# A change to a kernel

A Trainium2 kernel in raw Bass. Each change is traced through the code before it is run; then its result is given, and at the end why.

## The inputs

From the reference program:

~~~python
kernel_name = 'mk_pixart_seq_d4_seqx_r8_2205f4'
~~~

The reference program's inputs, by name, type and shape:

~~~text
x: float32 [32, 128, 128]
cond_1024: float32 [32, 128]
ctx_1024: float32 [32, 77, 128]
mask_BxS2_bf1: bool [32, 77]
mask_SxS_bk0: bool [128, 128]
L0_xcond_adaLN_W: float32 [128, 1152]
L0_xcond_adaLN_b: float32 [1152]
L0_xcond_norm1_w: float32 [128]
L0_xcond_qkv_W: float32 [128, 384]
L0_xcond_attn_out_W: float32 [128, 128]
L0_xcond_normc_w: float32 [128]
L0_xcond_cq_W: float32 [128, 128]
L0_xcond_ck_W: float32 [128, 128]
L0_xcond_cv_W: float32 [128, 128]
L0_xcond_co_W: float32 [128, 128]
L0_xcond_norm2_w: float32 [128]
L0_xcond_mlp_W1: float32 [128, 512]
L0_xcond_mlp_b1: float32 [512]
L0_xcond_mlp_W2: float32 [512, 128]
L0_xcond_mlp_b2: float32 [128]
L1_xcond_ln_gamma: float32 [128]
L1_xcond_ln_beta: float32 [128]
L1_xcond_Wq: float32 [128, 128]
L1_xcond_Wk: float32 [128, 128]
L1_xcond_Wv: float32 [128, 128]
L1_xcond_router_W: float32 [384, 3]
L1_xcond_router_b: float32 [3]
L1_xcond_e_w1: float32 [3, 384, 256]
L1_xcond_e_b1: float32 [3, 256]
L1_xcond_e_w2: float32 [3, 256, 128]
L1_xcond_e_b2: float32 [3, 128]
L1_xcond_gate_w1: float32 [384, 128]
L1_xcond_gate_b1: float32 [128]
L1_xcond_gate_w2: float32 [128, 128]
L1_xcond_gate_b2: float32 [128]
L1_xcond_out_w: float32 [128, 128]
L1_xcond_out_b: float32 [128]
L2_xcond_Wq: float32 [128, 128]
L2_xcond_bq: float32 [128]
L2_xcond_Wkv: float32 [128, 256]
L2_xcond_bkv: float32 [256]
L2_xcond_Wp: float32 [128, 128]
L2_xcond_bp: float32 [128]
L2_xcond_Wss_q: float32 [128, 256]
L2_xcond_bss_q: float32 [256]
L2_xcond_Wss_kv: float32 [128, 256]
L2_xcond_bss_kv: float32 [256]
L3_xcond_ln1_g: float32 [128]
L3_xcond_ln1_b: float32 [128]
L3_xcond_aff1_w: float32 [128, 256]
L3_xcond_aff1_b: float32 [256]
L3_xcond_ln2_g: float32 [128]
L3_xcond_ln2_b: float32 [128]
L3_xcond_aff2_w: float32 [128, 256]
L3_xcond_aff2_b: float32 [256]
L3_xcond_sa_qw: float32 [128, 128]
L3_xcond_sa_qb: float32 [128]
L3_xcond_sa_kw: float32 [128, 128]
L3_xcond_sa_kb: float32 [128]
L3_xcond_sa_vw: float32 [128, 128]
L3_xcond_sa_vb: float32 [128]
L3_xcond_sa_ow: float32 [128, 128]
L3_xcond_sa_ob: float32 [128]
L3_xcond_ca_qw: float32 [128, 128]
L3_xcond_ca_qb: float32 [128]
L3_xcond_ca_kw: float32 [128, 128]
L3_xcond_ca_kb: float32 [128]
L3_xcond_ca_vw: float32 [128, 128]
L3_xcond_ca_vb: float32 [128]
L3_xcond_ca_ow: float32 [128, 128]
L3_xcond_ca_ob: float32 [128]
L3_xcond_ffn_w1: float32 [128, 512]
L3_xcond_ffn_b1: float32 [512]
L3_xcond_ffn_w2: float32 [512, 128]
L3_xcond_ffn_b2: float32 [128]
~~~

## The kernel

This version passes the check below. Parts that the changes do not touch are left out, as marked.

~~~python
from contextlib import ExitStack
import numpy as np
import concourse.bass as bass
from concourse import mybir
F32 = mybir.dt.float32
F32R = mybir.dt.float32r
BF16 = mybir.dt.bfloat16
U8 = mybir.dt.uint8
U32 = mybir.dt.uint32
ALU = mybir.AluOpType
ACT = mybir.ActivationFunctionType
AX_X = mybir.AxisListType.X
B, S, D = 32, 128, 128
NH, HD = 16, 8
NG, NJ, TILE = 4, 4, 32
SK = 77
NE, RH, DFF = 3, 256, 512
# ... lines 18 to 21 left out
QUAD = 4
# ... lines 23 to 44 left out
NB = B // QUAD
NQ = 5 * NB
# ... lines 47 to 51 left out
PHASES = [(0, 2 * NB), (2 * NB, NQ)]
TAIL = 2 * NB + 2
class Waits:
    def __init__(self, engine):
        self.engine, self.met = engine, {}
    def wait_ge(self, sem, value):
        if value > self.met.get(id(sem), 0):
            self.engine.wait_ge(sem, value)
            self.met[id(sem)] = value
class Layer:
    def __init__(self, name, first, nk, mask):
        self.name, self.first, self.nk, self.mask = name, first, nk, mask
# ... lines 64 to 68 left out
def layer_of(q):
    return LAYERS[q // NB]
class Norm:
    def __init__(self, index, k, slot, kind, q):
        self.index, self.k, self.slot, self.kind, self.q, self.c = index, k, slot, kind, q, q % NB
        self.family = int(kind in ("l2k", "l0m", "l3f"))
        self.n = SK if kind == "l2k" else S
        self.cols = QUAD * self.n
def norms():
    found = []
    for phase, (lo, hi) in enumerate(PHASES):
# ... lines 80 to 89 left out
    for i, (_, slot, kind, q) in enumerate(found):
        family = int(kind in ("l2k", "l0m", "l3f"))
# ... lines 92 to 94 left out
NORMS = norms()
NORM_OF = {(it.kind, it.q): it for it in NORMS}
NORM_AT = [{it.slot: it for it in NORMS if (it.q >= 2 * NB) == bool(phase)} for phase in range(2)]
# ... lines 98 to 100 left out
def slots_of(it):
    n, (lo, hi) = it.index - A_NORMS, (4 * q for q in PHASES[it.q >= 2 * NB])
# ... lines 103 to 107 left out
    if last < lo + 3 or it.slot > hi:
        at = [last] * QUAD
    elif it.family:
        at = [last - 2 if it.kind == "l2k" else last - 1, last - 1, last, last]
    elif last < 4 * NB:
        at = [last - 1, last - 1, last, last]
    else:
        at = [last - 2, last, last, last]
# ... lines 116 to 124 left out
DVE_SETUP = ["mask_f", "live4", "live32", "cos0", "sin0", "dead_bc", "l0mod0", "l0A0",
# ... lines 126 to 129 left out
DVE_AT = {name: k + 1 for k, name in enumerate(DVE_SETUP)}
# ... lines 131 to 139 left out
def build(nc, a, out_x):
    with ExitStack() as ctx:
# ... lines 142 to 145 left out
        def sem(name):
            return ctx.enter_context(nc.semaphore(name))
# ... lines 148 to 153 left out
        for group in (EARLY, LATE):
            at = 0
# ... lines 156 to 159 left out
        for p, items in PACKS:
            at = 0
# ... lines 162 to 173 left out
        neg_qk, neg_kq = sb("neg_qk", [128, NG, S], BF16), sb("neg_kq", [128, NG, S], BF16)
        ident_bf, ones_bf = sb("ident_bf", [128, 128], BF16), sb("ones_bf", [128, 128], BF16)
# ... lines 176 to 182 left out
        live_bc = sb("live_bc", [128, B])
# ... lines 184 to 203 left out
        q_ring = [sb(f"q_ring{i}", [128, NJ, 2 * S]) for i in range(PAIRS)]
        k_ring = [sb(f"k_ring{i}", [128, NJ, 2 * S]) for i in range(PAIRS)]
        kblk_r = [sb(f"kblk_r{i}", [128, NJ * S], F32R) for i in range(2)]
        VCOLS = QUAD * NH * TILE
        v = sb("v", [128, 2 * VCOLS + TILE])
        negmax = [sb(f"negmax{i}", [128, NG, QUAD * NJ]) for i in range(2)]
        nblk = [sb(f"nblk{i}", [128, NJ * S], BF16) for i in range(2)]
        max_parts = sb("max_parts", [128, NG, 2, QUAD * NJ], BF16)
# ... lines 212 to 216 left out
        scores = psum("scores", [128, NG, 512])
        row_scores = psum("row_scores", [128, 2, 512])
        quad_bank, av_bank = psum("quads", [128, 512]), psum("weighed", [128, 512])
        banks = [scores[:, j, :] for j in range(NG)] + [row_scores[:, j, :] for j in range(2)] + [quad_bank[:, :], av_bank[:, :]]
        weighed_cols, max_cols = slice(0, 2 * S), slice(2 * S, 3 * S)
        ld = {key: sem("ld_" + key) for key in ["mask_qk", "mask_kv", "ctx", "neg_row", "rows", "gate_rows"]
# ... lines 223 to 225 left out
        stored, gates_stored = sem("stored"), sem("gates_stored")
        def L(name):
            return ld[pack_of[name]]
        dve_setup, pe_setup, act_setup, pool_setup, pool_zeroed = (sem(s) for s in ("dve_setup", "pe_setup", "act_setup", "pool_setup", "pool_zeroed"))
        ln_bn, ln_stats, ln_log, ln_rstd = ([sem(f"{s}{f}") for f in range(2)] for s in ("ln_bn", "ln_stats", "ln_log", "ln_rstd"))
        ln_centred, ln_xhat, ln_turned, ln_scaled, ln_done = sem("ln_centred"), sem("ln_xhat"), sem("ln_turned"), sem("ln_scaled"), sem("ln_done")
        raw_turned, raw_done = sem("raw_turned"), sem("raw_done")
        proj_q, proj_k, proj_v, rope_first, rope_turned = (sem(s) for s in ("proj_q", "proj_k", "proj_v", "rope_first", "rope_turned"))
# ... lines 234 to 240 stand in the diff
        attnT_done, wo_done, wo_read = sem("attnT_done"), sem("wo_done"), sem("wo_read")
        x_gated, x_summed, x_biased, ffn_biased = sem("x_gated"), sem("x_summed"), sem("x_biased"), sem("ffn_biased")
        mlp_in, mlp_act, mlp_out, mlp_read, mlp_delta, mlp_added = (
            sem("mlp_" + s) for s in ("in", "act", "out", "read", "delta", "added"))
        fold_in, fold_mm, fold_done = sem("fold_in"), sem("fold_mm"), sem("fold_done")
        r_bn, r_stats, r_log, r_rstd, r_centred, r_xhat, r_turned, r_nx = (
            sem("r_" + s) for s in ("bn", "stats", "log", "rstd", "centred", "xhat", "turned", "nx"))
        r_keys_mm, r_keys, r_scores, r_max, r_sub, r_exp, r_sum, r_rec, r_p = (
            sem("r_" + s) for s in ("keys_mm", "keys", "scores", "max", "sub", "exp", "sum", "rec", "p"))
        r_turned_p, r_pT, r_ev, r_evT, r_logits, r_own, r_logged = (
            sem("r_" + s) for s in ("turned_p", "pT", "ev", "evT", "logits", "own", "logged"))
        r_lmax, r_lsub, r_lexp, r_lsum, r_lrec, r_probs = (sem("r_" + s) for s in ("lmax", "lsub", "lexp", "lsum", "lrec", "probs"))
        h_mm, h_z, h_done, g_mm, g_z, g_tanh, g_sig = (sem(s) for s in ("h_mm", "h_z", "h_done", "g_mm", "g_z", "g_tanh", "g_sig"))
        m_mm, m_in, m_step, m_done, d_mul, d_added = (sem(s) for s in ("m_mm", "m_in", "m_step", "m_done", "d_mul", "d_added"))
        silu_c_done = sem("silu_c_done")
        mod_mm, mod_done, bias_in, bias_mm, bias_done = (sem(s) for s in ("mod_mm", "mod_done", "bias_in", "bias_mm", "bias_done"))
        ffn_in, ffn_act, ffn_out, ffn_x = sem("ffn_in"), sem("ffn_act"), sem("ffn_out"), sem("ffn_x")
# ... lines 258 to 261 left out
        def affine(it):
            seqs = slice(it.c * QUAD, (it.c + 1) * QUAD)
            if it.kind in ("l0", "l0c", "l0m"):
                i = ("l0", "l0c", "l0m").index(it.kind)
                ready, value = ((dve_setup, DVE_AT["l0A0"]), (dve_setup, DVE_AT["l0mod_live"]), (act_setup, ACT_AT["l0A2"]))[i]
# ... lines 267 to 307 left out
        def ctx_of(use):
            return ctx_tok[(use - 1) % 3][0:SK, :] if use else ctx_first[:, :]
# ... lines 310 to 326 left out
        def k_bank(q):
            return quad_bank[:, :] if q else scores[:, 1, :]
        def rope_by_pool(q, which):
            return layer_of(q).rope and (q, which) != (0, 1)
        def mod_bank(c):
            return row_scores[:, 1, :] if c < 2 else scores[:, 0, :]
# ... lines 333 to 338 left out
        def keys_of(m, nk):
            return k_ring[m % PAIRS].rearrange("p j k -> p (j k)")[:, 0:NJ * 2 * nk].rearrange("p (j k) -> p j k", j=NJ)
        def q_ready(q):
            return (rope_done, 2 * q + 1) if layer_of(q).rope else (q_done, q - NB + 1)
        def affine_by_act(it):
            own = PHASES[it.q >= 2 * NB]
            inside = 4 * own[0] <= it.slot < 4 * own[1]
            return A_NORMS + 3 <= it.index < A_NORMS + 7 or inside and not it.family and layer_of(it.slot // QUAD).nk == S
        def scaled_among(count):
            return sum(not affine_by_act(o) for o in NORMS[:count])
        def turned_read(it):
# ... lines 350 to 357 stand in the diff
            return scores[:, 1, :] if q + 2 in (2 * NB, 2 * NB + 1, NQ, NQ + 1) else quad_bank[:, :]
        def q_by_act(q):
            return NB <= q < 2 * NB or q >= 2 * NB + 1
        def first_quad(n):
            return any(4 * lo <= n < 4 * lo + 4 for lo, _ in PHASES)
        def from_end(n):
            return min(4 * hi - n for _, hi in PHASES if n < 4 * hi)
        def score_banks(n, h):
            return row_scores[:, :, :] if h and n % 2 and from_end(n) <= 5 else scores[:, 2 * h:2 * h + 2, :]
        def row_banks(n, h):
            return scores[:, 2:4, :] if h == 0 and first_quad(n) else row_scores[:, :, :]
        def row_banks_read(n, h):
            return max_done, 2 * n + h - (1 if first_quad(n) else 0)
# ... lines 371 to 374 left out
        live32, dead_bc = p[1][0:TILE, 6, :], p[1][:, 7, :]
        gates, gate_rows = p[1][0:B, 0:3, :], p[1][0:B, 3:6, :]
        flat = lambda t: t.rearrange("p a b -> p (a b)")
        four = lambda i, k: flat(p[i][:, NJ * k:NJ * (k + 1), :])
        by_key = lambda t: t[:, 0:QUAD * SK].rearrange("p (b k) -> p b k", b=QUAD)
# ... lines 380 to 383 left out
        router_in, b2_in = p[0][:, NJ, 0:B * NE], p[0][:, NJ + 1:NJ + 1 + NE, :]
# ... lines 385 to 407 left out
        def tensor_program(e):
            w = Waits(e)
            def spread_live():
                w.wait_ge(ld["const"], 16)
                w.wait_ge(dve_setup, DVE_AT["live32"])
                e.matmul(av_bank[:, 0:S], W["ones"][0:TILE, :], live32, start=True, stop=True).then_inc(pe_setup, 1)
# ... lines 414 to 420 left out
            def gates_and_context():
                w.wait_ge(dve_setup, DVE_AT["live_diag"])
                for i in range(3):
                    at = (3 * i + 2) * D
# ... lines 425 to 428 left out
            def keep_busy(times, bank):
                for _ in range(times):
                    e.matmul(bank, ident, W["ones"], start=True, stop=True)
# ... lines 432 to 436 left out
            def turn_normed(it):
                w.wait_ge(ln_xhat, it.index + 1)
                for s in range(QUAD):
                    mm = e.transpose(turned_bank(it)[:, s * it.n:(s + 1) * it.n], xh[it.family][0:it.n, s, :],
                                     ident[0:it.n, 0:it.n])
                mm.then_inc(ln_turned, 1)
# ... lines 443 to 453 left out
            def project_q(q, seqs=slice(0, QUAD)):
                layer = layer_of(q)
                at = slice(seqs.start * S, seqs.stop * S)
                w.wait_ge(L(layer.wq), 16)
                xn_ready(q)
                mm = e.matmul(quad_bank[:, at], W[layer.wq], xn[q % 3][:, at], start=True, stop=True)
                if seqs.stop == QUAD:
                    mm.then_inc(proj_q, 1)
            def project_k(q, seqs=slice(0, QUAD)):
                layer = layer_of(q)
                at = slice(seqs.start * layer.nk, seqs.stop * layer.nk)
# ... lines 465 to 468 left out
                mm = e.matmul(k_bank(q)[:, at], W[layer.wk], kv_source(q)[:, at], start=True, stop=True)
                if seqs.stop == QUAD:
                    mm.then_inc(proj_k, 1)
            def project_v(q):
                layer = layer_of(q)
                w.wait_ge(act_setup, ACT_AT["l0mod1"])
                for s in range(QUAD):
                    mm = e.matmul(scores[0:layer.nk, 0, s * D:(s + 1) * D],
                                  kv_source(q)[:, s * layer.nk:(s + 1) * layer.nk], W[layer.wv], start=True, stop=True)
                mm.then_inc(proj_v, 1)
            def project_out(q):
                w.wait_ge(attnT_done, QUAD * (q + 1))
                for s in range(QUAD):
# ... lines 482 to 505 stand in the diff
                if layer.mask == "kv":
                    w.wait_ge(ld["neg_row"], 64)
                    w.wait_ge(act_setup, ACT_AT["ones_bf"])
                    b = n % B
                    for i in range(2):
                        g = 2 * h + i
                        e.matmul(row_banks(n, h)[:, i, 0:cols], ones_bf[TILE * g:TILE * g + 1, :],
                                 neg_row[TILE * g:TILE * g + 1, b:b + 1, :].to_broadcast([1, NJ, SK]),
                                 start=True, stop=False, skip_group_check=True, tile_position=(TILE * g, 0))
# ... lines 515 to 523 stand in the diff
                if q and layer_of(q - 1).nk == S:
                    w.wait_ge(nat_done, 4 * q - (2 if layer_of(q - 1).mask == "qk" else 1))
                e.matmul(av_bank[:, max_cols], max_parts[:, :, :, :].rearrange("p g h c -> p (g h c)"), ident_bf[:, :],
                         start=True, stop=True).then_inc(negmax_turned, 1)
            def mask_scores(n, h):
                w.wait_ge(exp_done, 2 * n - 1)
                w.wait_ge(act_setup, ACT_AT["neg_kq"])
                for c in range(NG):
                    for g in (2 * h, 2 * h + 1):
                        at = slice(TILE * g, TILE * (g + 1))
                        mm = e.matmul(scores[TILE * c:TILE * (c + 1), g, :], ident_bf[at, at],
                                      neg_kq[at, c, :].unsqueeze(1).to_broadcast([TILE, NJ, S]), start=not h, stop=bool(h),
                                      skip_group_check=True, tile_position=(TILE * g, TILE * c))
                if h:
                    mm.then_inc(shifted, 1)
            def exact(n):
                q, s = divmod(n, QUAD)
                layer, nk = layer_of(q), layer_of(q).nk
                if from_end(n) <= 5:
                    w.wait_ge(exp_done, 2 * n - 1)
                    w.wait_ge(max_done, 2 * (n + from_end(n)))
                else:
                    w.wait_ge(exp_done, 2 * n)
                m, half = divmod(n, 2)
                w.wait_ge(*pair_landed(m))
                for j in range(NJ):
                    for g in range(NG):
                        at = slice(TILE * g, TILE * (g + 1))
                        mm = e.matmul(score_banks(n, g // 2)[0:nk, g % 2, j * S:(j + 1) * S],
                                      keys_of(m, nk)[at, j, half * nk:(half + 1) * nk].bitcast(F32R),
                                      q_ring[m % PAIRS][at, j, half * S:(half + 1) * S].bitcast(F32R),
                                      start=j == 0 and (layer.mask != "qk" or g >= 2), stop=False, skip_group_check=True,
                                      tile_position=(TILE * g, 0))
                mm.then_inc(scores_done, 1)
            def shift(n, h):
                q, s = divmod(n, QUAD)
                nk = layer_of(q).nk
                masked_after = h and layer_of(q).mask == "qk"
                w.wait_ge(nblk_done, q + 1)
                w.wait_ge(act_setup, ACT_AT["select"])
                for i in range(2):
                    at = slice(TILE * (2 * h + i), TILE * (2 * h + i + 1))
                    mm = e.matmul(score_banks(n, h)[0:nk, i, :], select[at, s, 0:nk], nblk[q % 2][at, :], start=False, stop=not masked_after,
                                  skip_group_check=True, tile_position=(TILE * (2 * h + i), 0))
                if not masked_after:
                    mm.then_inc(shifted, 1)
            def weigh(n):
                q, s = divmod(n, QUAD)
                nk = layer_of(q).nk
                w.wait_ge(exp_done, 2 * n + 2)
                w.wait_ge(v_done, q + 1)
                w.wait_ge(nat_done, n)
                for g in range(NG):
                    i2, i1 = divmod(g, 2)
                    for j in range(NJ):
                        at = q % 2 * VCOLS + (s * NH + g * NJ + j) * TILE + (0 if i1 else 16)
                        mm = e.matmul(av_bank[TILE * j:TILE * j + TILE, i2 * S:(i2 + 1) * S], v[0:nk, at:at + TILE],
                                      p[n % 2][0:nk, g * NJ + j, :], start=i1 == 0, stop=i1 == 1, skip_group_check=True,
                                      tile_position=(0, TILE * j))
                mm.then_inc(av_done, 1)
            def first_layer(phase, c, hi, chunks=range(4)):
                weight, in_done, act_done = (("l0_w1", mlp_in, mlp_act), ("l3_w1", ffn_in, ffn_act))[phase]
                w.wait_ge(L(weight), 16)
                w.wait_ge(max_done, 8 * hi)
                w.wait_ge(exp_done, 8 * hi - (2 if chunks.stop == 2 else 0))
# ... lines 589 to 603 left out
            def attention(phase, first=-16, last=None):
                lo, hi = PHASES[phase]
                end = 4 * hi + TAIL if last is None else 4 * lo + last
                jobs, quads, norm_at = range(4 * lo, 4 * hi), range(lo, hi), NORM_AT[phase]
                def scores_read(t):
                    qi, cl = divmod(t, QUAD)
                    if t in norm_at and not turned_in_quads(norm_at[t]):
# ... lines 611 to 617 stand in the diff
                    if cl == 0 and qi + 2 in quads and qi + 2 != 0:
                        if layer_of(qi + 2).rope:
                            w.wait_ge(rope_half, 4 * (qi + 2) + 4)
                        else:
                            w.wait_ge(k_done, qi + 2 - NB + 1)
                    if cl == 1 and qi + 3 in quads and layer_of(qi + 3).name == "l3c":
                        w.wait_ge(raw_done, (qi + 3) % NB + 1)
                    if t in norm_at and turned_in_quads(norm_at[t]):
                        w.wait_ge(*turned_read(norm_at[t]))
                    if cl == 2 and qi - 2 in quads and qi < hi:
                        w.wait_ge(wo_read, qi - 1)
                    if cl == 3 and qi + 3 in quads:
                        if layer_of(qi + 3).rope:
                            w.wait_ge(rope_half, 4 * (qi + 3) + 2)
                        else:
# ... lines 633 to 642 stand in the diff
                        project_k(0)
                    if cl in (0, 3) or t in norm_at or cl == 1 and qi + 3 in quads or cl == 2 and qi - 2 in quads:
                        for back in range(1, QUAD + 1):
                            quads_read(t - back)
                    if cl == 0 and qi + 2 in quads and t != -2 * QUAD:
                        project_k(qi + 2)
                    if cl == 1 and qi + 3 in quads and layer_of(qi + 3).name == "l3c":
                        turn_x(qi + 3)
                    if t in norm_at and turned_in_quads(norm_at[t]):
                        turn_normed(norm_at[t])
                    if cl == 2 and qi - 2 in quads:
                        if qi >= hi:
                            w.wait_ge(exp_done, early)
# ... lines 656 to 658 left out
                for t in range(4 * lo + first, end):
                    qi, cl = divmod(t, QUAD)
                    masked = t in jobs and layer_of(qi).mask == "qk"
                    wide = t in jobs and layer_of(qi).nk == S
                    if t in (4 * lo, 4 * lo + 1):
                        w.wait_ge(max_done, 8 * lo + 8)
                    if t in jobs and not wide:
                        scores_read(t - 1)
# ... lines 667 to 673 stand in the diff
                    if t + 5 in jobs:
                        rows(t + 5, 1)
                    scores_read(t - 1)
                    if wide:
                        exact(t)
# ... lines 679 to 700 stand in the diff
                        turn_max(qi + 1)
                    if phase == 0 and last is None:
                        first_prototypes(t - 4 * hi)
                    if t == -11:
                        modulate(range(2, 9))
                    if t == -8:
# ... lines 707 to 713 stand in the diff
                    if second_layer_at(t, hi) is not None:
                        second_layer(phase, second_layer_at(t, hi), hi)
                    if phase == 0 and folding_at(t, hi) is not None:
                        fold_weights(folding_at(t, hi))
            def first_prototypes(slot):
                if slot == 11:
                    w.wait_ge(exp_done, 16 * NB)
# ... lines 721 to 723 left out
                if slot == 12:
                    turn_nx(0)
                if slot == 13:
                    prototype_scores(0)
                if slot == 14:
                    turn_weights(0)
                if slot == 15:
                    w.wait_ge(ln_done, A_NORMS)
                    evidence(0)
                if slot == 17:
                    evidence_logits(0)
                    project_keys(1)
            def hidden_layer(c, k):
# ... lines 737 to 740 left out
                for part, src in ((0, nx[c % 2]), (1, evT[c % 2][:, :])):
                    at = part * NE * RH + (k - 1) * 128
                    weight = W["l1_w1"][:, at:at + 128] if k else W["l1_gw1"][:, part * D:(part + 1) * D]
                    mm = e.matmul(bank, weight, src, start=(part == 0), stop=(part == 1))
                mm.then_inc(h_mm, 1)
            def expert_mix(c, s):
# ... lines 747 to 754 left out
                if last:
                    e.matmul(bank[:, 0:NE * D], ident, b2_rows[:, :], start=True, stop=False, skip_group_check=True)
                for m in range(NE):
                    for r in range(2):
                        k = 2 * m + r
                        mm = e.matmul(bank[:, m * D:(m + 1) * D], hidden[c % 2][k + 1][:, s * S:(s + 1) * S],
                                      W["l1_w2T"][:, k * D:(k + 1) * D], start=(r == 0 and not last), stop=(r == 1),
                                      skip_group_check=last)
# ... lines 763 to 771 left out
            def project_keys(i):
                w.wait_ge(r_evT, i)
                e.matmul(bank_x[:, 0:QUAD * SK], W["l1_qT"], quad(ctxT, i), start=True, stop=True).then_inc(r_keys_mm, 1)
# ... lines 775 to 894 left out
            def fold_weights(k):
                w.wait_ge(L("l1_qT"), 16)
                w.wait_ge(wo_read, 2 * NB - 2)
                w.wait_ge(ln_scaled, scaled_among(NORM_AT[0][8 * NB - 1].index + 1))
                w.wait_ge(fold_done, k)
                out = bank_x
                if k == 0:
                    w.wait_ge(fold_in, 1)
                    for c in range(6):
                        at = 2 * NE * RH + c * 128
# ... lines 905 to 929 left out
        def vector_program(e):
# ... lines 931 to 941 left out
            def setup_masks():
# ... lines 943 to 945 left out
                w.wait_ge(dve_setup, DVE_AT["mask_f"])
                e.tensor_reduce(live4[:, :], mask_rc[0], AX_X, ALU.max).then_inc(dve_setup, 1)
                w.wait_ge(dve_setup, DVE_AT["live4"])
                e.tensor_tensor(live32.rearrange("p (c s) -> p c s", c=NG), ident[0:TILE, 0:TILE].unsqueeze(1).to_broadcast([TILE, NG, TILE]),
                                live4[0:TILE, :].unsqueeze(2).to_broadcast([TILE, NG, TILE]), ALU.mult).then_inc(dve_setup, 1)
            def setup_rope():
                w.wait_ge(pe_setup, PE_AT["live"])
                for table, src in ((cos_live, W["rope_cos"]), (sin_live, W["rope_sin"])):
                    e.tensor_tensor(table[:, 0, :], av_bank[:, 0:S], src, ALU.mult).then_inc(dve_setup, 1)
                e.tensor_scalar(dead_bc, av_bank[:, 0:S], -1.0, 1.0, ALU.mult, ALU.add).then_inc(dve_setup, 1)
            def setup_modulation():
                w.wait_ge(pe_setup, PE_AT["ada0"])
                e.tensor_tensor(l0mod[:, 0:2, :], mod_bank(0)[:, 0:2 * B].rearrange("p (c b) -> p c b", c=2),
                                W["l0_ada_b"][:, 0:2].unsqueeze(2).to_broadcast([128, 2, B]), ALU.add).then_inc(dve_setup, 1)
                w.wait_ge(dve_setup, DVE_AT["l0mod0"])
                e.tensor_scalar(l0A[0][:, :], l0mod[:, 1, :], 1.0, W["l0_norm1"], ALU.add, ALU.mult).then_inc(dve_setup, 1)
            def setup_row_mask():
                e.tensor_scalar(dead4[:, :], live4[:, :], -1.0, 1.0, ALU.mult, ALU.add).then_inc(dve_setup, 1)
                w.wait_ge(dve_setup, DVE_AT["dead4"])
                e.tensor_tensor(lift_rc[0], mask_rc[0], dead4[:, :].unsqueeze(2).to_broadcast([128, NG, S]),
                                ALU.max).then_inc(dve_setup, 1)
                w.wait_ge(dve_setup, DVE_AT["lift_rows"])
                e.tensor_scalar(neg_qk[:, :, :], lift_rc[0], -1.0, -MASKED, ALU.add, ALU.mult).then_inc(dve_setup, 1)
            def setup_column_mask():
                w.wait_ge(dve_setup, DVE_AT["dead_bc"])
                e.tensor_tensor(lift_rc[1], mask_rc[1], dead_bc.unsqueeze(1).to_broadcast([128, NG, S]), ALU.max).then_inc(dve_setup, 1)
            def setup_context_mask():
                w.wait_ge(ld["mask_kv"], 16)
                e.tensor_copy(mk[:, :], mask_kv[:, :]).then_inc(dve_setup, 1)
                w.wait_ge(dve_setup, DVE_AT["mk"])
                e.tensor_reduce(live_b[:, :], mk[:, :], AX_X, ALU.max).then_inc(dve_setup, 1)
                w.wait_ge(dve_setup, DVE_AT["live_b"])
                e.tensor_scalar(dead_b[:, :], live_b[:, :], -1.0, 1.0, ALU.mult, ALU.add).then_inc(dve_setup, 1)
                w.wait_ge(dve_setup, DVE_AT["dead_b"])
                e.tensor_scalar(lift_b[:, :], mk[:, :], dead_b[:, 0:1], -1.0, ALU.max, ALU.add).then_inc(dve_setup, 1)
                w.wait_ge(dve_setup, DVE_AT["lift_b"])
                e.tensor_scalar(neg_bk[:, :], lift_b[:, :], -MASKED, None, ALU.mult).then_inc(dve_setup, 1)
                w.wait_ge(dve_setup, DVE_AT["neg_bk"])
                e.tensor_copy(neg_bk_bf[:, :], neg_bk[:, :]).then_inc(dve_setup, 1)
                e.tensor_scalar(live_diag[:, :], ident[0:B, 0:B], live_b[:, 0:1], None, ALU.mult).then_inc(dve_setup, 1)
            def setup_gates():
# ... lines 987 to 990 left out
                e.tensor_copy(neg_kb[:, :], av_bank[0:SK, 3 * D:3 * D + B]).then_inc(dve_setup, 1)
                e.tensor_copy(live_bc[:, :], av_bank[:, 3 * D + B:3 * D + 2 * B]).then_inc(dve_setup, 1)
                w.wait_ge(dve_setup, DVE_AT["live_bc"])
                w.wait_ge(act_setup, ACT_AT["l0A2"])
                for t in (l0A[1][:, :], l0mod[:, 3, :]):
                    e.tensor_tensor(t, t, live_bc[:, :], ALU.mult).then_inc(dve_setup, 1)
            def scale_normed(it):
                scale, _, ready, value = affine(it)
                w.wait_ge(ready, value)
                w.wait_ge(ln_turned, it.index + 1)
                w.wait_ge(ln_done, it.index)
                e.tensor_tensor(by_seq(hat[:, 0:it.cols]), by_seq(turned_bank(it)[:, 0:it.cols]),
                                scale.unsqueeze(2).to_broadcast([128, QUAD, it.n]), ALU.mult).then_inc(ln_scaled, 1)
            def rotate(q, which):
# ... lines 1005 to 1008 left out
                w.wait_ge(dve_setup, DVE_AT["sin0"])
# ... lines 1010 to 1015 left out
                e.stream_shuffle(rot[which][:, :], bank, [i ^ (NJ * HD // 2) for i in range(TILE)]).then_inc(rope_half, 1)
# ... lines 1017 to 1028 left out
            def row_max(n, h):
                q, s = divmod(n, QUAD)
                nk = layer_of(q).nk
                w.wait_ge(rows_done, 2 * n + h + 1)
                w.wait_ge(max_split, q - 1)
                e.tensor_reduce(negmax[q % 2][:, 2 * h:2 * h + 2, s * NJ:(s + 1) * NJ],
                                row_banks(n, h)[:, :, 0:NJ * nk].rearrange("p g (j k) -> p g j k", j=NJ), AX_X, ALU.max,
                                negate=True).then_inc(max_done, 1)
            def spread_max(q):
                w.wait_ge(negmax_turned, q + 1)
                w.wait_ge(shifted, 8 * (q - 1))
                e.tensor_tensor(nblk[q % 2][:, :].rearrange("p (j s) -> p j s", j=NJ),
                                av_bank[:, max_cols].unsqueeze(1).to_broadcast([128, NJ, S]),
                                W["row_head"].unsqueeze(2).to_broadcast([128, NJ, S]), ALU.mult).then_inc(nblk_done, 1)
            def turn_blocks(n):
                w.wait_ge(av_done, n + 1)
                w.wait_ge(attn_done, n - 1)
                e.transpose(nat[n % 2][:, :, :].rearrange("p c (i s) -> p (c i) s", i=NG),
                            av_bank[:, weighed_cols].rearrange("p (i b s) -> p b i s", i=2, b=NG)).then_inc(nat_done, 1)
# ... lines 1048 to 1130 left out
            def softmax_max(i):
                scores_i = bank_y[:, 0:QUAD * KR].rearrange("p (b k) -> p b k", b=QUAD)
                w.wait_ge(r_scores, i + 1)
                e.tensor_reduce(r_m[:, :], scores_i[:, :, 0:SK], AX_X, ALU.max).then_inc(r_max, 1)
# ... lines 1135 to 1140 left out
            def softmax_divide(i):
# ... lines 1142 to 1146 left out
                e.tensor_tensor(weights[i % 2], weights[i % 2], r_rden[:, :].unsqueeze(2).to_broadcast([128, QUAD, SK]),
                                ALU.mult).then_inc(r_p, 1)
            def router_max(i):
# ... lines 1150 to 1158 left out
                e.tensor_tensor(r_le[:, :, :], r_lg[:, :, :], r_lm[:, :].unsqueeze(2).to_broadcast([128, QUAD, NE]),
                                ALU.subtract).then_inc(r_lsub, 1)
            def attention(phase, first=-16, last=None):
                lo, hi = PHASES[phase]
                end = 4 * hi + TAIL if last is None else 4 * lo + last
                jobs, quads, norm_at = range(4 * lo, 4 * hi), range(lo, hi), NORM_AT[phase]
                def stats(t):
                    for k, (it, seqs) in enumerate(STATS_AT.get((phase == 1, t), ())):
# ... lines 1167 to 1169 left out
                def gap_stats(t):
                    return t in jobs and layer_of(t // QUAD).nk != S and t % QUAD < 2 and (phase == 1, t) in STATS_AT
                def deferred(t):
                    return t in jobs and t + 1 in jobs and layer_of(t // QUAD).nk != S
                def own_affine(t):
                    if t in norm_at and not norm_at[t].family and not affine_by_act(norm_at[t]):
                        scale_normed(norm_at[t])
                def own_residual(t):
                    qi, cl = divmod(t, QUAD)
                    if cl == 2 and qi - 2 in quads and not sum_by_pool(qi - 2):
                        residual(qi - 2)
                for t in range(4 * lo + first, end):
# ... lines 1182 to 1192 stand in the diff
                        turn_back(t - 3)
                    if gap_stats(t):
                        it, seqs = STATS_AT[phase == 1, t][0]
                        take_stats(it, seqs[0:1])
                    if t - 1 in jobs and wide:
                        turn_blocks(t - 1)
                    if t + 6 in jobs:
                        row_max(t + 6, 0)
                    if cl == 0 and qi + 2 in quads and layer_of(qi + 2).rope:
                        rotate(qi + 2, 1)
                    if cl == 3 and qi + 3 in quads and layer_of(qi + 3).rope:
# ... lines 1204 to 1212 stand in the diff
                    if t - 1 in jobs and not wide:
                        turn_blocks(t - 1)
                    if masked and cl == 2 and qi + 1 in quads:
                        spread_max(qi + 1)
                    if not deferred(t):
                        own_affine(t)
                    if not wide:
                        stats(t)
                    if not wide and not deferred(t):
                        own_residual(t)
# ... lines 1223 to 1235 left out
                    if phase == 0 and last is None:
# ... lines 1237 to 1243 left out
                    if c is not None and phase == 0:
                        gated_perceptron(c, hi)
                    elif c is not None:
# ... lines 1247 to 1249 left out
                    if phase == 0 and folding_at(t, hi) is not None:
# ... lines 1251 to 1302 left out
            def modulation(k):
                n, bias = MODS[k], ("l2_ssq_b", "l2_sskv_b", "l3_aff1_b", "l3_aff2_b")[k]
                w.wait_ge(mod_mm, k + 1)
                e.tensor_tensor(l2mod[n][:, :, :], bank_x[:, 0:2 * B].rearrange("p (c b) -> p c b", c=2),
                                W[bias][:, 0:2].unsqueeze(2).to_broadcast([128, 2, B]), ALU.add).then_inc(mod_done, 1)
# ... lines 1308 to 1377 left out
        def scalar_program(e):
            w = Waits(e)
            e.preload_act_table_set("natural_log_exp_and_others")
            def setup_constants():
# ... lines 1382 to 1384 left out
                e.copy(ident_bf[:, :], ident).then_inc(act_setup, 1)
                e.copy(select[:, :, :], W["slot_rows"].unsqueeze(2).to_broadcast([128, QUAD, S])).then_inc(act_setup, 1)
# ... lines 1387 to 1395 left out
            def setup_column_mask():
                w.wait_ge(dve_setup, DVE_AT["lift_cols"])
# ... lines 1398 to 1414 left out
            def round_q(q):
                ready, value = q_ready(q)
                w.wait_ge(ready, value)
                w.wait_ge(rows_done, 8 * (q - 3) + 8)
# ... lines 1419 to 1427 left out
            def scale_and_shift(it):
# ... lines 1429 to 1435 left out
                for s in range(QUAD):
                    at = slice(s * it.n, (s + 1) * it.n)
# ... lines 1438 to 1470 left out
            def round_max(q):
                w.wait_ge(max_done, 8 * q + 8)
                w.wait_ge(negmax_turned, q)
                e.copy(max_parts[:, :, 0, :], negmax[q % 2][:, :, :]).then_inc(max_rounded, 1)
            def take_v(q):
                nk = layer_of(q).nk
                at = q % 2 * VCOLS + 16
# ... lines 1478 to 1480 left out
                e.copy(v[0:nk, at:at + VCOLS].rearrange("p (h c) -> p h c", c=TILE)[:, :, 0:HD],
                       scores[0:nk, 0, :].rearrange("p (h d) -> p h d", d=HD)).then_inc(v_done, 1)
            def exponentiate(n, h):
                layer, nk, b = layer_of(n // QUAD), layer_of(n // QUAD).nk, n % B
# ... lines 1485 to 1491 left out
                e.activation(p[n % 2][0:nk, 8 * h:8 * h + 8, :],
                             score_banks(n, h)[0:nk].rearrange("p g (j q) -> p (g j) q", j=NJ), ACT.Exp,
                             bias=hide, scale=HEAD_SCALE).then_inc(exp_done, 1)
            def first_prototypes(slot):
# ... lines 1496 to 1505 left out
                if slot == 15:
                    take_evidence(0)
                if slot == 17:
# ... lines 1509 to 1513 left out
            def take_keys(i):
                w.wait_ge(r_keys_mm, i + 1)
                w.wait_ge(r_scores, i - 1)
                e.copy(keys[i % 2][:, :, 0:SK], by_key(bank_x)).then_inc(r_keys, 1)
            def take_weights(i):
                w.wait_ge(r_turned_p, i + 1)
                w.wait_ge(r_ev, i - 1)
                e.copy(weightsT[i % 2][0:SK, :], bank_y[0:SK, :]).then_inc(r_pT, 1)
# ... lines 1522 to 1525 left out
            def attention(phase, first=-16, last=None):
                lo, hi = PHASES[phase]
                end = 4 * hi + TAIL if last is None else 4 * lo + last
                jobs, quads, norm_at = range(4 * lo, 4 * hi), range(lo, hi), NORM_AT[phase]
                for t in range(4 * lo + first, end):
                    qi, cl = divmod(t, QUAD)
                    roots = ROOT_AT.get((phase == 1, t), ())
# ... lines 1533 to 1535 left out
                        root(it)
                    if t in jobs:
                        exponentiate(t, 0)
                    if cl == 2 and qi + 1 in quads:
                        round_max(qi + 1)
                    if cl == 3 and qi + 2 in quads:
                        round_k(qi + 2)
                    if t in jobs:
# ... lines 1544 to 1550 stand in the diff
                    if cl == 1 and qi + 3 in quads and layer_of(qi + 3).name == "l3c":
                        take_x(qi + 3)
                    if cl == 1 and qi + 2 in quads and qi + 2 != 2 * NB:
                        round_q(qi + 2)
                    if t == 8 * NB - 8 and phase == 1:
                        round_q(2 * NB)
                    if t in norm_at and affine_by_act(norm_at[t]):
                        scale_and_shift(norm_at[t])
# ... lines 1559 to 1566 left out
                    if phase == 0 and last is None:
                        first_prototypes(t - 4 * hi)
                    if first_layer_at(t, hi) is not None:
# ... lines 1570 to 1630 left out
        def pool_program(e):
# ... lines 1632 to 1653 left out
            def spread_k(n):
                q, s = divmod(n, QUAD)
                nk = layer_of(q).nk
                ready, value = k_ready(q)
                w.wait_ge(ready, value)
                w.wait_ge(rows_done, 2 * n - 2)
                e.tensor_tensor(kblk_r[n % 2][:, 0:NJ * nk].rearrange("p (j k) -> p j k", j=NJ),
                                k_of[q % 3][:, s * nk:(s + 1) * nk].unsqueeze(1).to_broadcast([128, NJ, nk]),
                                W["own_head"].unsqueeze(2).to_broadcast([128, NJ, nk]), ALU.mult).then_inc(kblk_r_done, 1)
# ... lines 1663 to 1679 left out
            def shift_normed(it):
# ... lines 1681 to 1687 left out
                e.tensor_tensor(by_seq(norm_target(it)), by_seq(hat[:, 0:it.cols]),
                                shift.unsqueeze(2).to_broadcast([128, QUAD, it.n]), ALU.add).then_inc(ln_done, 1)
# ... lines 1690 to 1693 left out
            def normalise(n):
                w.wait_ge(rden_done, n + 1)
                w.wait_ge(attnT_done, n - 1)
                e.tensor_tensor(attn[n % 2][:, :].rearrange("p (k d) -> p k d", d=HD),
                                nat[n % 2][:, :, :].rearrange("p i (k c) -> p (i k) c", c=16)[:, :, 0:HD],
                                rden[n % 2][:, :].unsqueeze(2).to_broadcast([128, NH, HD]), ALU.mult).then_inc(attn_done, 1)
            def add_rows(c, row, done):
                xs = x[:, c * QUAD:(c + 1) * QUAD, :]
                e.tensor_tensor(xs, xs, R[row].unsqueeze(1).to_broadcast([128, QUAD, D]), ALU.add).then_inc(done, 1)
# ... lines 1703 to 1712 left out
            def attention(phase, first=-16, last=None):
                lo, hi = PHASES[phase]
                end = 4 * hi + TAIL if last is None else 4 * lo + last
                jobs, quads, norm_at = range(4 * lo, 4 * hi), range(lo, hi), NORM_AT[phase]
# ... lines 1717 to 1798 left out
        def sync_program(e):
# ... lines 1800 to 1807 left out
            e.dma_start(gate_rows, a["gate_rows"].unsqueeze(0).to_broadcast([B, 3, D])).then_inc(ld["gate_rows"], 16)
# ... lines 1809 to 1812 left out
            w.wait_ge(dve_setup, DVE_AT["neg_bk_bf"])
            for g in range(NG):
                e.dma_start(neg_row[TILE * g:TILE * g + 1, :, :], neg_bk_bf[:, :]).then_inc(ld["neg_row"], 16)
            w.wait_ge(dve_setup, DVE_AT["gates"])
            e.dma_start(gates_hbm.rearrange("g b d -> b g d"), gates).then_inc(gates_stored, 16)
            e.dma_start(packs["w_mlp"], a["w_mlp"]).then_inc(ld["w_mlp"], 16)
            e.dma_start(rows_bc[:, :, :], a["rows"].unsqueeze(0).to_broadcast([128, len(ROWS), D])).then_inc(ld["rows"], 16)
# ... lines 1820 to 1834 left out
            def stack_pair(m):
                q, half = divmod(m, 2)
                nk = layer_of(q).nk
# ... lines 1838 to 1842 left out
                for x, (of_q, of_k) in enumerate(PARTS):
                    k_src = k_of[q % 3] if of_k else k_high[q % 2][:, :].bitcast(F32)
                    e.dma_start(keys_of(m, nk)[x:128:NJ, :, :], k_src[:, k_at]).then_inc(landed, 16)
                for x, (of_q, of_k) in reversed(list(enumerate(PARTS))):
                    q_src = q_of[q % 3] if of_q else qr[q % 3][:, :].bitcast(F32)
                    e.dma_start(q_ring[m % PAIRS][x:128:NJ, :, :], q_src[:, q_at]).then_inc(landed, 16)
# ... lines 1849 to 1913 left out
def kernel(**inputs):
# ... lines 1915 to 1928 left out
    for layer, n, names in (("L0", "l0", ("mlp_W1", "mlp_b1", "mlp_W2", "mlp_b2")),
                            ("L3", "l3", ("ffn_w1", "ffn_b1", "ffn_w2", "ffn_b2"))):
# ... lines 1931 to 1968 left out
    mask = i["mask_SxS_bk0"].view(np.uint8)
    mask = np.stack([m.reshape(NG, TILE, S).transpose(1, 0, 2) for m in (mask, mask.T)], axis=1)
# ... lines 1971 to 1979 left out
~~~

## The check

Each version is built for the chip and then run in the instruction-level simulator with its race detector on. The run must end, and the outputs must be finite and agree with the reference within bounds. A version can fail by a data race, a semaphore race, a deadlock, NaN or inf, wrong values, a read of memory that it has not written, or a refusal by the build. The simulator fills memory that was never written with NaN and refuses most reads of bytes that still belong to an earlier tile.

## Change 1, to the kernel above

~~~diff
--- before.py
+++ after.py
@@ -234,7 +234,7 @@
         rope_half, rope_done, q_done, k_done = sem("rope_half"), sem("rope_done"), sem("q_done"), sem("k_done")
         qr_done, v_done, kblk_r_done = sem("qr_done"), sem("v_done"), sem("kblk_r_done")
         k_rounded, q_split, k_split = sem("k_rounded"), sem("q_split"), sem("k_split")
-        rows_in, rows_done, max_done = sem("rows_in"), sem("rows_done"), sem("max_done")
+        rows_done, max_done = sem("rows_done"), sem("max_done")
         negmax_turned, max_rounded, max_split, nblk_done = (sem(s) for s in ("negmax_turned", "max_rounded", "max_split", "nblk_done"))
         scores_done, shifted, exp_done, av_done = sem("scores_done"), sem("shifted"), sem("exp_done"), sem("av_done")
         nat_done, rden_done, attn_done = sem("nat_done"), sem("rden_done"), sem("attn_done")
@@ -350,8 +350,15 @@
             if affine_by_act(it):
                 return ln_done, it.index + 1
             return ln_scaled, scaled_among(it.index + 1)
+        def values_at(qi):
+            return 1 if 0 <= qi < NQ and layer_of(qi).nk == S else 2
         def turned_in_quads(it):
-            return not it.family or 0 < 4 * PHASES[it.q >= 2 * NB][1] - it.slot <= 5
+            return not it.family or 0 < 4 * PHASES[it.q >= 2 * NB][1] - it.slot <= 9
+        def turned_ahead(t):
+            phase = t >= 8 * NB
+            it = NORM_AT[phase].get(t)
+            return (it is not None and not turned_in_quads(it) and t // QUAD + 1 < PHASES[phase][1] and t >= 4 * PHASES[phase][0]
+                    and layer_of(t // QUAD).nk == SK)
         def turned_bank(it):
             return quad_bank[:, :] if turned_in_quads(it) else scores[:, 1, :]
         def out_bank(q):
@@ -482,24 +489,20 @@
                     mm = e.matmul(out_bank(q)[:, s * D:(s + 1) * D], attnT[q % 2][:, s * S:(s + 1) * S],
                                   W[layer_of(q).wo], start=True, stop=True)
                 mm.then_inc(wo_done, 1)
-            def mask_rows(n, h, opens):
+            def mask_rows(n, h):
                 if layer_of(n // QUAD).mask == "qk":
                     w.wait_ge(dve_setup, DVE_AT["neg_qk"])
                     w.wait_ge(act_setup, ACT_AT["ident_bf"])
-                    if opens:
-                        w.wait_ge(*row_banks_read(n, h))
+                    w.wait_ge(*row_banks_read(n, h))
                     for i in range(2):
                         at = slice(TILE * (2 * h + i), TILE * (2 * h + i + 1))
                         for c in range(NG):
-                            mm = e.matmul(row_banks(n, h)[TILE * c:TILE * (c + 1), i, :], ident_bf[at, at],
-                                          neg_qk[at, c, :].unsqueeze(1).to_broadcast([TILE, NJ, S]), start=opens,
-                                          stop=not opens, skip_group_check=True, tile_position=(TILE * (2 * h + i), TILE * c))
-                    if not opens:
-                        mm.then_inc(rows_done, 1)
+                            e.matmul(row_banks(n, h)[TILE * c:TILE * (c + 1), i, :], ident_bf[at, at],
+                                     neg_qk[at, c, :].unsqueeze(1).to_broadcast([TILE, NJ, S]), start=True, stop=False,
+                                     skip_group_check=True, tile_position=(TILE * (2 * h + i), TILE * c))
             def rows(n, h):
                 q, s = divmod(n, QUAD)
                 layer, cols = layer_of(q), NJ * layer_of(q).nk
-                masked_after = layer.mask == "qk" and h == 0
                 w.wait_ge(kblk_r_done, n + 1)
                 w.wait_ge(qr_done, q + 1)
                 w.wait_ge(*row_banks_read(n, h))
@@ -515,9 +518,8 @@
                 for i in range(2):
                     at = slice(TILE * (2 * h + i), TILE * (2 * h + i + 1))
                     mm = e.matmul(row_banks(n, h)[:, i, 0:cols], qr[q % 3][at, s * S:(s + 1) * S], kblk_r[n % 2][at, 0:cols],
-                                  start=layer.mask is None or masked_after, stop=not masked_after, skip_group_check=True,
-                                  tile_position=(TILE * (2 * h + i), 0))
-                mm.then_inc(rows_in if masked_after else rows_done, 1)
+                                  start=layer.mask is None, stop=True, skip_group_check=True, tile_position=(TILE * (2 * h + i), 0))
+                mm.then_inc(rows_done, 1)
             def turn_max(q):
                 w.wait_ge(max_split, q + 1)
                 w.wait_ge(act_setup, ACT_AT["ident_bf"])
@@ -611,7 +613,7 @@
                         w.wait_ge(*turned_read(norm_at[t]))
                     if cl == 2 and qi - 2 in quads and qi >= hi:
                         w.wait_ge(wo_read, qi - 1)
-                    if cl == 2 and qi + 1 in quads:
+                    if cl == values_at(qi) and qi + 1 in quads:
                         w.wait_ge(v_done, qi + 2)
                 def quads_read(t):
                     qi, cl = divmod(t, QUAD)
@@ -633,10 +635,10 @@
                             w.wait_ge(q_done, qi + 3 - NB + 1)
                 def quad_work(t, qi, cl):
                     early = max(min(2 * t + 1, 8 * hi), 8 * lo)
-                    if cl == 2 and qi + 1 in quads:
+                    if cl == values_at(qi) and qi + 1 in quads:
                         w.wait_ge(exp_done, early)
                         project_v(qi + 1)
-                    if t in norm_at and not turned_in_quads(norm_at[t]):
+                    if t in norm_at and not turned_in_quads(norm_at[t]) and not (t in jobs and turned_ahead(t)):
                         w.wait_ge(exp_done, early)
                         turn_normed(norm_at[t])
                     if t == -2 * QUAD:
@@ -667,7 +669,7 @@
                         exact(t)
                         shift(t, 0)
                     if t + 5 in jobs:
-                        mask_rows(t + 5, 1, True)
+                        mask_rows(t + 5, 1)
                     if masked:
                         scores_read(t - 1)
                         mask_scores(t, 0)
@@ -679,22 +681,33 @@
                         shift(t, 0)
                     if t in jobs:
                         shift(t, 1)
-                    if masked:
-                        mask_scores(t, 1)
-                        if cl == 3 and qi + 1 in quads:
-                            w.wait_ge(nblk_done, qi + 2)
+                    if masked and cl == 3 and qi + 1 in quads:
+                        w.wait_ge(nblk_done, qi + 2)
                     if phase == 1 and t in (4 * lo - 2, 4 * lo - 1):
                         keep_busy(4, av_bank[:, 0:128])
                     if t == 4 * hi:
                         first_layer(phase, 0, hi, range(2))
+                    ahead = t in jobs and turned_ahead(t)
+                    if ahead:
+                        turn_max(qi + 1)
                     if t - 1 in jobs:
                         weigh(t - 1)
+                    if ahead:
+                        w.wait_ge(exp_done, 2 * t + 1)
+                        turn_normed(norm_at[t])
+                    if masked:
+                        mask_scores(t, 1)
+                    if t in (-5, -2):
+                        keep_busy(3 if t == -5 else 8, scores[:, 0, 0:128])
+                    if t in (-1, 4 * lo) and t != 0:
+                        w.wait_ge(dve_setup, DVE_AT["live_bc"])
+                        keep_busy(5 if t == -1 else 3, av_bank[:, 0:128])
                     if t + 6 in jobs:
+                        mask_rows(t + 6, 0)
                         rows(t + 6, 0)
-                        mask_rows(t + 6, 0, False)
                     if t in (-6, -4, -3):
                         keep_busy(3, scores[:, 0, 0:128])
-                    if not masked and cl == 3 and qi + 1 in quads:
+                    if not masked and not ahead and cl == 3 and qi + 1 in quads:
                         turn_max(qi + 1)
                     quad_work(t, qi, cl)
                     if masked and cl == 2 and qi + 1 in quads:
@@ -707,7 +720,7 @@
                         gates_and_context()
                     if t == -7:
                         w.wait_ge(act_setup, ACT_AT["l0mod1"])
-                        keep_busy(5, scores[:, 0, 0:128])
+                        keep_busy(9, scores[:, 0, 0:128])
                     c = first_layer_at(t, hi)
                     if c is not None:
                         first_layer(phase, c, hi, range(0 if c else 2, 4))
@@ -1182,11 +1195,19 @@
                     qi, cl = divmod(t, QUAD)
                     masked = t in jobs and layer_of(qi).mask == "qk"
                     wide = t in jobs and layer_of(qi).nk == S
+                    ahead = t in jobs and turned_ahead(t)
+                    if ahead and deferred(t - 1):
+                        own_residual(t - 1)
                     if t + 5 in jobs:
                         row_max(t + 5, 1)
+                    if ahead:
+                        spread_max(qi + 1)
+                        if not affine_by_act(norm_at[t]):
+                            scale_normed(norm_at[t])
                     if deferred(t - 1):
                         own_affine(t - 1)
-                        own_residual(t - 1)
+                        if not ahead:
+                            own_residual(t - 1)
                     if t - 2 in jobs:
                         invert(t - 2)
                     if t - 3 in jobs:
@@ -1204,9 +1225,9 @@
                         rotate(qi + 3, 0)
                     if wide:
                         stats(t)
-                    if not masked and cl == 3 and qi + 1 in quads:
+                    if not masked and not ahead and cl == 3 and qi + 1 in quads:
                         spread_max(qi + 1)
-                    if t in norm_at and norm_at[t].family and not affine_by_act(norm_at[t]):
+                    if t in norm_at and norm_at[t].family and not ahead and not affine_by_act(norm_at[t]):
                         scale_normed(norm_at[t])
                     if wide:
                         own_residual(t)
@@ -1544,7 +1565,7 @@
                         exponentiate(t, 1)
                     if cl == 0 and qi + 2 in quads and not layer_of(qi + 2).rope:
                         take_k(qi + 2)
-                    if cl == 2 and qi + 1 in quads:
+                    if cl == values_at(qi) and qi + 1 in quads:
                         take_v(qi + 1)
                     if cl == 2 and qi - 2 in quads and sum_by_pool(qi - 2):
                         take_out(qi - 2)
~~~

### Trace

1. The diff in order.
 - `rows_in` is dropped, one semaphore fewer.
 - `values_at(qi)` is new: 1 where nk is S, else 2. `turned_in_quads` widens from 5 to 9 slots before a phase end. `turned_ahead(t)` is new.
 - `mask_rows` loses `opens`. It always writes with start=True, stop=False, and signals nothing.
 - `rows` starts only if the layer has no mask, always stops, and increments `rows_done`.
 - `scores_read`, TensorE `quad_work` and ScalarE `take_v` move from cl 2 to `values_at(qi)`.
 - The TensorE loop moves `turn_max` and `turn_normed` forward on "ahead" slots, puts `mask_scores(t, 1)` after `weigh`, and adds `keep_busy` calls on `scores[:, 0]` and `av_bank`.
 - The VectorE loop moves `spread_max`, `scale_normed` and `own_residual` on ahead slots.

2. `rows_in`: could a left reader remain? The printed lines use it only in the old `rows`. `row_banks_read` waits on `max_done`, and `row_max` on `rows_done` at 2n+h+1. Each `rows(n,h)` now gives exactly one `rows_done` increment, masked or not. Before, a masked h=0 got its increment from `mask_rows`. The counts agree.

3. Mask before keys for h=0. For "qk", `mask_rows(t+6, 0)` now precedes `rows(t+6, 0)` and starts the group over four column tiles c, 32 partitions each, from row tile g into bank i. `rows` then adds with start=False over 128 partitions in the same row tile (32g, 0). This is the shape h=1 already had, with `mask_rows(t+5, 1, True)` ahead of its `rows`. Both writers of a bank use one row tile, so the PSUM rule on different row tiles is respected. The Trainium skill (PSUM) says a matmul without first_mm adds where the bit is set; the four column tiles set all quadrants and all 512 columns (NJ*S = 512). For "kv", `mask_rows` does nothing and `rows` starts with its own ones_bf matmul. For h=0 and mask None, start is True. The wait `row_banks_read(n, 0)`, at `max_done` 2n (or 2n-1 on a first quad), now precedes the mask write unconditionally. For a first-quad n with h=0, `row_banks` is `scores[:, 2:4]`, and reader n-1,h=0 has value 2(n-1)+1 = 2n-1. That fits.
 For those first jobs, `scores[:,2:4]` may hold earlier contents, but the old `rows` wrote there at the same slot under the same wait. The dve_setup and act_setup waits move earlier inside the same slot; neg_qk and ident_bf come from setup work that `dve_setup` and `act_setup` count.

4. `values_at`: `project_v(qi+1)` writes `scores[:,0]` at cl 1 for wide layers. TensorE waits `exp_done` at `early` = 2t+1, so exponentiate(t,0) has read the half with banks 0 and 1. `exact(t+1)` overwrites bank 0 after `scores_read(t)`, which waits `v_done` qi+2 at the same cl. These agree. For qi = -1, values_at is 2, as before. What else uses `scores[:,0]` at cl 1? `mask_scores(t+1, 0)` comes after `scores_read(t)`; does `mask_scores(t,1)` still write bank 0 in slot t? It writes g = 2, 3 with h=1. So bank 0 is safe.
 `v` is double-buffered by q%2: quad qi+1 shares with qi-1. `take_v` at t = 4qi+1 overwrites the half read by weigh(4qi-1), which TensorE issues at slot 4qi. Lines 1478 to 1480, which hold its guard, are left out, but TensorE order helps: `proj_v` comes from project_v in slot 4qi+1, after weigh(4qi-1) and weigh(4qi). The Trainium skill (tensor engine) says matmuls complete in program order, so an increment of `proj_v` implies weigh(4qi-1) is finished. The ScalarE read follows it.
 Is kv_source(qi+1) ready one slot earlier? xn[(qi+1)%3] was used by project_k(qi+1) at slot 4(qi-1), with a wait in the left-out lines of xn_ready or project_k; complete by then.

5. `take_v` position on ScalarE: it follows exponentiate(t,1), which needs `shifted` from slot t, issued before `quad_work`. At cl 1 TensorE waits `exp_done` 2t+1, which ScalarE gives with h=0 before that. No cycle. Does TensorE need `v_done` before ScalarE can reach it? The `scores_read(t)` wait sits in slot t+1, or at its start for narrow; ScalarE reaches take_v in slot t after exponentiate(t,1), all of whose inputs are issued. Fine.

6. `turned_in_quads` 9: family norms with slot 4hi-9 to 4hi-1 now use quad_bank. `affine`, `turned_read` and `turned_bank` follow this by function, so all three engines share it. `quads_read` waits `turned_read` for the quad case, and `quad_work` runs the four-back reads for any t in norm_at. A norm in slot t writes quad_bank after the reads of t-1 to t-4. Within one slot, do two quad uses collide? At cl 0 project_k(qi+2), at cl 3 project_q(qi+3), at cl 2 project_out(qi-2): such combinations need a norm in the same slot. The 4hi-9 to 4hi-6 slots lie at cl 3, 0, 1, 2 of quads hi-3 and hi-2. project_k(qi+2) with qi = hi-2 is outside; at 4hi-9, qi = hi-3 and cl = 3, project_q(hi) is outside. At 4hi-6, cl 2, project_out(hi-4) writes `out_bank(hi-4)`. `out_bank(q)` is scores[:,1] only if q+2 is 2NB, 2NB+1, NQ or NQ+1; q = hi-4 gives hi-2, so quad_bank. A family norm at 4hi-6 would collide with project_out, so is there one? slots_of is left out; l2k, l0m and l3f slot positions are not printed. Printed lines show non-family norms always in quads and project_out in quads at cl 2, so norms must avoid cl 2 or rely on in-slot order; `quad_work` order does not show a separation. For family norms the same slot choice is hidden.

7. `turned_ahead`: requires nk SK at t//QUAD, a norm not in quads, and qi+1 < hi. The code calls `turn_max(qi+1)` for any ahead t without a test of cl. If cl were not 3, `turn_max` and `spread_max` would run early and be skipped at no slot, so `negmax_turned` would exceed its count. So does a family norm in a narrow layer fall only on cl 3? SK layers appear in phase 0 (l0m) and phase 1; slots are left out, but the passing layout treats `scores[:,1]` at any cl. The change pairs the two, which presumes cl 3. Not decidable from printed lines.

8. Ahead order, taking cl 3. `turn_max(qi+1)` now precedes weigh(t-1), both in `av_bank`. max_cols is columns 256 to 383, weighed columns 0 to 255: one bank, the 8th.
 Its wait is `max_split` >= qi+2, from round_max(qi+1) at ScalarE cl 2, which needs `max_done` 8(qi+1)+8, i.e. row_max(4qi+7, 1). At t = 4qi+3, `row_max(t+5,1)` is row n = 4qi+8; n = 4qi+7 is t+4, done at slot t-1. Fine.
 Bank conflict: VectorE's `turn_blocks(t-2)` reads av_bank in slot t-1; `turn_max` for q with layer_of(q-1).nk == S waits `nat_done` 4q-2 or 4q-1, but here layer_of(qi) is SK, so no such wait is made. Old order had weigh(t-1) before it, which waits `nat_done` t-1, covering turn_blocks(t-2). Now `turn_max` runs before that weigh. What earlier wait covers turn_blocks(t-2)? weigh(t-2) in slot t-1 waits `nat_done` t-2, covering only turn_blocks(t-3). The wait `max_split` follows row_max(t+4,1), issued at the head of VectorE slot t-1, before narrow `turn_blocks(t-2)` late in slot t-1.

9. Does another TensorE wait reach it? In slot t: `rows(t+5,1)` waits `max_done` 2(t+5)+1, given by row_max(t+5,0), which VectorE issues in slot t-1 before `turn_blocks(t-2)` there. exact(t) waits `exp_done` 2t, ScalarE's exponentiate(t-1,1), no VectorE tie to nat. `scores_read(t-1)` waits turned_read of norms, at t-1 if any. `shift` waits nblk_done q+1, older. So could VectorE's transpose read of av_bank overlap turn_max's write? VectorE lines 1204 to 1212 print `turn_blocks(t-1)` for not wide after row_max(t+6,0) and the rotates. Thus in slot t-1, turn_blocks(t-2) is after every `max_done` increment TensorE has seen. Line 1 of `turn_max` before the diff shows the passing code adding a `nat_done` wait exactly for layers where order fails; the narrow case relied on weigh.

10. Is the order supplied through another chain? turn_blocks(t-2) needs av_done t-1 from weigh(t-2) in slot t-1, which precedes turn_max in TensorE order. Its completion must pass back by `nat_done` >= t-1 or by a later VectorE increment. exp chain: `exact` (from_end <= 5) does not add it. k_done or wo_read waits belong to cl 2 residual: own_residual(t-1) now runs in slot t, after. `scores_read(t-1)` with cl 2 waits `v_done`, ScalarE only, and `wo_read` only for qi >= hi. The lines of `turn_max` are printed and its waits are only max_split, act_setup and the conditional wait. On the printed lines nothing orders the read.

11. Forecast. The mask reorder and the earlier values close. The fault met first is `turn_max` writing max_cols in the av_bank while `turn_blocks(t-2)` may still read weighed_cols of the same bank; the Trainium skill (PSUM) says such engine pairs collide even on disjoint columns. The remaining doubt is whether ahead slots exist and whether an unseen wait sits between. A bank conflict is expected.

Verdict before the run: it fails with a data race (chance of passing: 42 in 100).

### Result

The version failed with a data race.

~~~text
PsumBankConflict: PSUM bank conflict (core 0): PE WRITE(weighed) and the earlier DVE READ(weighed) both use PSUM bank 7, partitions 0-31, and nothing orders them: the earlier instruction is DVE instruction #456 and engine PE is only synchronized with DVE instructions through #455.
Prior Instruction I-11841 : DVE StreamTranspose wait:S[av_done]>=46 out=[dt.float32@nat1_set:[[256, 128], [1, 256]]] in=[dt.float32@weighed_set:[[512, 128], [32, 4], [128, 2], [1, 32]]]  update:S[nat_done]++1
Current Instruction I-3770 :  PE Matmult wait:S[max_split]>=13 out=[dt.float32@weighed_set+256:[[512, 128], [1, 128]]] in=[dt.bfloat16@ident_bf_set:[[128, 128], [1, 128]], dt.bfloat16@max_parts_set:[[128, 128], [1, 128]]] start_tensor_calc=True stop_tensor_calc=True tile_size=(128, 128) tile_position=(0, 0)  update:S[negmax_turned]++1
~~~

## Trying a fix

Steps 8 to 10 found it. PE's `max_split`>=13 is `turn_max(12)`, t=47; DVE's `av_done`>=46 is `turn_blocks(45)`. `weigh(46)` waits `nat_done` 46. Putting `turn_max` after it also keeps `weigh(46)` from overwriting bank 7 during `spread_max(12)`, which a `nat_done` wait alone would miss.

~~~diff
--- before.py
+++ after.py
@@ -689,9 +689,8 @@
                         first_layer(phase, 0, hi, range(2))
                     ahead = t in jobs and turned_ahead(t)
-                    if ahead:
-                        turn_max(qi + 1)
                     if t - 1 in jobs:
                         weigh(t - 1)
                     if ahead:
+                        turn_max(qi + 1)
                         w.wait_ge(exp_done, 2 * t + 1)
                         turn_normed(norm_at[t])
~~~

`weigh(t - 1)` now brings `nat_done` t-1 before `turn_max`, and the next `weigh(t)` waits for `turn_blocks(t - 1)`, which VectorE issues after `spread_max`. No wait or count is added, so the patch itself brings no cycle. The remaining risk is a later fault hidden by this one, in the early `scale_normed`, the wider `quad_bank` window or the left-out slots. Chance of passing: 72 in 100.

The patched version passed the check.

The pass confirms that `turn_max` behind `weigh(t - 1)` cures the fault; the patched version was not run on a chip. The patch gives up only the place of `turn_max` before that weigh. That no wait is added does not by itself rule out a cycle, because the `negmax_turned` increment now stands behind the waits of `weigh(t - 1)`; the passing run shows that none arises. "overwriting bank 7" should read colliding: the weigh writes `weighed_cols`, not `max_cols`, and no run showed that clash. Mending `turn_max` instead would need a `nat_done` wait, plus an `nblk_done` wait before the weigh.

## Why change 1 failed

The rule is the check's, and the Trainium skill's page on PSUM agrees: TensorE's write and VectorE's read of one bank and quadrant collide even at disjoint columns. Before the change, `w.wait_ge(nat_done, n)` in `weigh` protected the narrow-layer `turn_max` behind it. That page says such an overlap raises an error and mostly corrupts the read, so a chip would be exposed whenever the two meet in time.

The trace in hindsight. The forecast was right. Steps 8 and 9 decided it.

False details:
- Step 8, "from round_max(qi+1)": `round_max` increments `max_rounded`; the line that increments `max_split` is left out.
- Step 9, "Line 1 of `turn_max`": line 1 waits `max_split`; the conditional `nat_done` wait is later.
- Step 10, "k_done or wo_read waits belong to cl 2": the `k_done` wait stands under `if cl == 0`.
- Step 6, "`affine`, `turned_read` and `turned_bank` follow this by function": `turned_read` does not call `turned_in_quads`, and neither do the printed lines of `affine`; of the three only `turned_bank` is shown to follow the window.
- Step 6, "slots_of is left out": it is printed in part, and its printed lines only read `it.slot`.
- Step 9, "lines 1204 to 1212 print `turn_blocks(t-1)`": those lines end at `own_residual(t)`, and the narrow `turn_blocks(t - 1)` comes right after them; the order that the step states is right.

Steps 6 and 7 rested on the norms' slots, which `norms` sets in lines left out (80 to 89). The message settles that ahead slots exist. The patched version keeps both the 9-slot window and the `turn_max` call without a cl test, so those doubts end for the check.

To carry over. When an instruction is moved ahead of a neighbour on its engine, list the waits that the neighbour carried, and check, in PSUM by bank and quadrant and not by columns, whether another engine's access was ordered only through them.
